# A change to a kernel

A Trainium2 kernel in Tile. Each change is traced through the code before it is run; then its result is given, and at the end why.

## The inputs

The reference program's inputs, by name, type and shape:

~~~text
r_batch_user: int32 [16384, 69]
r_batch_label: int32 [16384, 1]
L0_rec_emb: float32 [100001, 96]
L0_rec_W1: float32 [384, 64]
L0_rec_b1: float32 [64]
L0_rec_a1: float32 [64]
L0_rec_W2: float32 [64, 16]
L0_rec_b2: float32 [16]
L0_rec_W3: float32 [16, 1]
L0_rec_b3: float32 [1]
L0_rec_Wf1: float32 [1056, 200]
L0_rec_bf1: float32 [200]
L0_rec_af1: float32 [200]
L0_rec_Wf2: float32 [200, 80]
L0_rec_bf2: float32 [80]
L0_rec_af2: float32 [80]
L0_rec_Wf3: float32 [80, 1]
L0_rec_bf3: float32 [1]
L0_rec_window: float32 [10, 69]
~~~

## The kernel

This version passes the check below.

~~~python
from contextlib import ExitStack
import numpy as np
import concourse.bass as bass
import concourse.tile as tile
from concourse import mybir
from concourse._compat import with_exitstack
from concourse.masks import make_identity
F32 = mybir.dt.float32
BF16 = mybir.dt.bfloat16
I32 = mybir.dt.int32
AF = mybir.ActivationFunctionType
ALU = mybir.AluOpType
PSUM = bass.MemoryType.PSUM
P = 128
B, F, E, G = 16384, 69, 96, 10
ITEM_NUM = 100000
H1, H2 = 64, 16
D1, D2 = 200, 80
DH = D1 // 2
BLK = 128
NT = BLK * F // P
NBLK = B // BLK
NB = 8
NIT = NBLK // NB
NS = 9
S_DICE = float(1.0 / np.sqrt(1.0 + 1e-9))
S_BN = float(1.0 / np.sqrt(1.0 + 1e-5))
CHUNKS = [list(range(4 * k, 4 * k + 4)) for k in range(16)] + [[64, 65, 66], [67, 68]]
NCH = len(CHUNKS)
S0 = [min(c[0] * P // F, BLK - NS) for c in CHUNKS]
GROUPS = [(0, 43), (43, 86), (86, 128)]
def first_sample(t):
    return t * P // F
def last_sample(t):
    return (t * P + P - 1) // F
def sample_rows():
    rows = np.zeros((NS, BLK * F), np.float32)
    for ch, s0 in zip(CHUNKS, S0):
        at = np.arange(ch[0] * P, (ch[-1] + 1) * P)
        rows[at // F - s0, at] = 1.0
    return rows
def tile_samples():
    at = np.arange(BLK * F)
    n = at // F - (at // P * P) // F
    return np.eye(3, dtype=np.float32)[n].reshape(NT, P, 3).transpose(1, 0, 2).copy()
@with_exitstack
def rec_kernel(
    ctx: ExitStack,
    tc: tile.TileContext,
    idx: bass.AP,
    emb: bass.AP,
    W1: bass.AP,
    b1: bass.AP,
    a1: bass.AP,
    W2T: bass.AP,
    b2: bass.AP,
    W3: bass.AP,
    b3: bass.AP,
    Wf1: bass.AP,
    bf1: bass.AP,
    af1: bass.AP,
    Wf2: bass.AP,
    bf2: bass.AP,
    af2: bass.AP,
    Wf3: bass.AP,
    bf3: bass.AP,
    wtok: bass.AP,
    rows: bass.AP,
    tsamp: bass.AP,
    out: bass.AP,
):
    nc = tc.nc
    const = ctx.enter_context(tc.tile_pool(name="const", bufs=1))
    ident = const.tile([P, P], F32, name="ident")
    make_identity(nc, ident)
    w1 = const.tile([E, 4, H1], F32, name="w1")
    nc.sync.dma_start(out=w1, in_=W1.rearrange("(k e) h -> e k h", e=E))
    Cq = const.tile([E, H1], F32, name="Cq")
    nc.vector.tensor_add(Cq, w1[:, 0, :], w1[:, 2, :])
    Wp = w1[:, 3, :]
    caug = [const.tile([E + NS, NCH, H1], F32, name=f"caug{i}") for i in range(2)]
    A = const.tile([E, H1], F32, name="A")
    nc.vector.tensor_sub(A, w1[:, 1, :], w1[:, 2, :])
    for c in caug:
        nc.vector.tensor_copy(c[0:E], A.rearrange("e (o h) -> e o h", o=1).to_broadcast([E, NCH, H1]))
    b1r = const.tile([E + NS, 1, H1], F32, name="b1r")
    nc.sync.dma_start(
        out=b1r[E : E + NS], in_=b1.rearrange("(o q h) -> o q h", o=1, q=1).to_broadcast([NS, 1, H1])
    )
    uT = []
    for k, ch in enumerate(CHUNKS):
        n = len(ch) * P
        t = const.tile([E + NS, n], F32, name=f"uT{k}")
        nc.sync.dma_start(out=t[E : E + NS, :], in_=rows[:, ch[0] * P : ch[0] * P + n])
        uT.append(t)
    def column(ap, name, n, copies=1):
        t = const.tile([n * copies, 1], F32, name=name)
        for i in range(copies):
            nc.sync.dma_start(out=t[i * n : (i + 1) * n, :], in_=ap.rearrange("(n o) -> n o", o=1))
        return t
    def one_minus(t, name):
        r = const.tile(list(t.shape), F32, name=name)
        nc.vector.tensor_scalar(r, t, -1.0, 1.0, ALU.mult, ALU.add)
        return r
    a1c = column(a1, "a1c", H1, 2)
    na1c = one_minus(a1c, "na1c")
    w2t = const.tile([H2, 2, H1], F32, name="w2t")
    for i in range(2):
        nc.sync.dma_start(out=w2t[:, i, :], in_=W2T)
    w3 = const.tile([H2, 1], F32, name="w3")
    nc.sync.dma_start(out=w3, in_=W3)
    b2c = column(b2, "b2c", H2)
    b3r = const.tile([P, 1], F32, name="b3r")
    nc.sync.dma_start(out=b3r, in_=b3.rearrange("(o n) -> o n", o=1).to_broadcast([P, 1]))
    b2m = const.tile([H2, P], F32, name="b2m")
    nc.vector.tensor_copy(b2m, b2c.to_broadcast([H2, P]))
    v2 = const.tile([P, 2], F32, name="v2")
    nc.vector.memset(v2, 0.0)
    bb = const.tile([P, 1], F32, name="bb")
    R = const.tile([P, NT, 3 * G], F32, name="R")
    wf1 = const.tile([E, G + 1, D1], F32, name="wf1")
    nc.scalar.dma_start(out=wf1, in_=Wf1.rearrange("(k e) n -> e k n", e=E))
    wf2 = const.tile([DH, 2, D2], F32, name="wf2")
    nc.scalar.dma_start(out=wf2, in_=Wf2.rearrange("(k e) n -> e k n", e=DH))
    wf3 = const.tile([D2, 1], F32, name="wf3")
    nc.scalar.dma_start(out=wf3, in_=Wf3)
    bf1c = [column(bf1[i * DH : (i + 1) * DH], f"bf1c{i}", DH) for i in range(2)]
    af1c = [column(af1[i * DH : (i + 1) * DH], f"af1c{i}", DH) for i in range(2)]
    bf2c = column(bf2, "bf2c", D2)
    af2c = column(af2, "af2c", D2)
    bf3c = column(bf3, "bf3c", 1)
    naf1c = [one_minus(t, f"naf1c{i}") for i, t in enumerate(af1c)]
    naf2c = one_minus(af2c, "naf2c")
    sbf1 = []
    for i in range(2):
        t = const.tile([DH, 1], F32, name=f"sbf1_{i}")
        nc.vector.tensor_scalar_mul(t, bf1c[i], S_BN)
        sbf1.append(t)
    sbf2 = const.tile([D2, 1], F32, name="sbf2")
    nc.vector.tensor_scalar_mul(sbf2, bf2c, S_BN)
    zrow = const.tile([1, 512], BF16, name="zrow")
    nc.vector.memset(zrow, 0.0)
    with tc.tile_pool(name="prep", bufs=1) as prep, tc.tile_pool(name="prep_ps", bufs=1, space=PSUM) as pps:
        wt = prep.tile([P, NT, 1, G], F32, name="wt")
        nc.scalar.dma_start(out=wt.rearrange("p t o g -> p t (o g)"), in_=wtok)
        ts = prep.tile([P, NT, 3, 1], F32, name="ts")
        nc.scalar.dma_start(out=ts.rearrange("p t k o -> p t (k o)"), in_=tsamp)
        nc.vector.tensor_tensor(
            R.rearrange("p t (k g) -> p t k g", k=3),
            wt.to_broadcast([P, NT, 3, G]),
            ts.to_broadcast([P, NT, 3, G]),
            ALU.mult,
        )
        pv = pps.tile([P, 1], F32, name="pv")
        nc.tensor.matmul(pv, w2t.rearrange("a i h -> a (i h)"), w3, start=True, stop=True)
        for i in range(2):
            nc.vector.tensor_copy(v2[i * H1 : (i + 1) * H1, i : i + 1], pv[i * H1 : (i + 1) * H1, :])
        pb = pps.tile([P, 1], F32, name="pb")
        nc.tensor.matmul(pb, b2m, w3, start=True, stop=True)
        nc.vector.tensor_add(bb, pb, b3r)
    ipool = ctx.enter_context(tc.tile_pool(name="ipool", bufs=1))
    upool = ctx.enter_context(tc.tile_pool(name="upool", bufs=10))
    bpool = ctx.enter_context(tc.tile_pool(name="bpool", bufs=2))
    cpool = ctx.enter_context(tc.tile_pool(name="cpool", bufs=3))
    ps_tr = ctx.enter_context(tc.tile_pool(name="ps_tr", bufs=2, space=PSUM))
    ps_h = ctx.enter_context(tc.tile_pool(name="ps_h", bufs=2, space=PSUM))
    ps_acc = ctx.enter_context(tc.tile_pool(name="ps_acc", bufs=2, space=PSUM))
    ps_m = ctx.enter_context(tc.tile_pool(name="ps_m", bufs=2, space=PSUM))
    def gather(dst, index):
        nc.gpsimd.indirect_dma_start(
            out=dst,
            out_offset=None,
            in_=emb,
            in_offset=bass.IndirectOffsetOnAxis(ap=index, axis=0),
        )
    def block_head(bi, ids):
        q = bpool.tile([P, E], F32, tag="q", name=f"q{bi}")
        gather(q, ids[:, NB * NT + bi : NB * NT + bi + 1])
        pq = ps_m.tile([E, BLK], F32, tag="m", name=f"pq{bi}")
        nc.tensor.transpose(pq, q, ident)
        qT = bpool.tile([E, BLK], F32, tag="qT", name=f"qT{bi}")
        nc.vector.tensor_copy(qT, pq)
        per = 6
        for k0 in range(0, NCH, per):
            pc = ps_m.tile([P, per, H1], F32, tag="m", name=f"pc{bi}_{k0}")
            for k in range(per):
                s0 = S0[k0 + k]
                nc.tensor.matmul(pc[E : E + NS, k, :], qT[:, s0 : s0 + NS], Cq, start=True, stop=True)
            nc.vector.tensor_tensor(
                caug[bi % 2][E : E + NS, k0 : k0 + per, :],
                pc[E : E + NS],
                b1r[E : E + NS].to_broadcast([NS, per, H1]),
                ALU.add,
            )
        return qT
    def times_q(dst, src, t0, n, qT):
        at = 0
        while at < n:
            s, r = divmod(t0 + at, F)
            if r == 0 and n - at >= F:
                m = (n - at) // F
                nc.vector.tensor_tensor(
                    dst[:, at : at + m * F].rearrange("e (m f) -> e m f", f=F),
                    src[:, at : at + m * F].rearrange("e (m f) -> e m f", f=F),
                    qT[:, s : s + m].rearrange("e (m o) -> e m o", o=1).to_broadcast([E, m, F]),
                    ALU.mult,
                )
                at += m * F
            else:
                m = min(F - r, n - at)
                nc.vector.tensor_tensor(
                    dst[:, at : at + m],
                    src[:, at : at + m],
                    qT[:, s : s + 1].to_broadcast([E, m]),
                    ALU.mult,
                )
                at += m
    def pair_part1(bi, pr, ids, qT):
        name = f"{bi}_{pr}"
        u = upool.tile([P, 8, E], F32, tag="u", name=f"u{name}")
        ph = ps_h.tile([P, 512], F32, tag="h", name=f"ph{name}")
        sizes = []
        for j in range(2):
            k = 2 * pr + j
            ch = CHUNKS[k]
            n = len(ch) * P
            sizes.append(n)
            ptr = ps_tr.tile([E, 512], F32, tag="tr", name=f"ptr{name}_{j}")
            for i, t in enumerate(ch):
                gather(u[:, 4 * j + i, :], ids[:, bi * NT + t : bi * NT + t + 1])
                nc.tensor.transpose(ptr[:, i * P : (i + 1) * P], u[:, 4 * j + i, :], ident)
            nc.scalar.copy(uT[k][0:E, :], ptr[:, 0:n])
            quT = cpool.tile([E, 512], F32, tag="quT", name=f"quT{name}_{j}")
            times_q(quT, uT[k][0:E, :], ch[0] * P, n, qT)
            o = ph[j * H1 : (j + 1) * H1, 0:n]
            nc.tensor.matmul(o, caug[bi % 2][:, k, :], uT[k], start=True, stop=False)
            nc.tensor.matmul(o, Wp, quT[:, 0:n], start=False, stop=True)
        y = cpool.tile([P, 512], F32, tag="y", name=f"y{name}")
        g = cpool.tile([P, 512], F32, tag="g", name=f"g{name}")
        if sizes[0] == sizes[1]:
            parts = [(0, P, sizes[0])]
        else:
            parts = [(0, H1, sizes[0]), (H1, P, sizes[1])]
        for lo, hi, n in parts:
            gs = g[lo:hi, 0:n]
            nc.scalar.activation(gs, ph[lo:hi, 0:n], AF.Sigmoid, scale=S_DICE)
            nc.scalar.activation(gs, gs, AF.Identity, bias=a1c[lo:hi], scale=na1c[lo:hi])
            nc.vector.tensor_mul(y[lo:hi, 0:n], ph[lo:hi, 0:n], gs)
        return u, y
    def pair_part2(bi, pr, mask, u, y, acc):
        name = f"{bi}_{pr}"
        chs = CHUNKS[2 * pr], CHUNKS[2 * pr + 1]
        patt = ps_m.tile([P, 2, 4], F32, tag="m", name=f"patt{name}")
        for i in range(len(chs[0])):
            cols = slice(i * P, (i + 1) * P)
            if i < len(chs[1]):
                nc.tensor.matmul(patt[:, :, i], y[:, cols], v2, start=True, stop=True)
            else:
                nc.tensor.matmul(patt[:, 0, i : i + 1], y[0:H1, cols], v2[0:H1, 0:1], start=True, stop=True)
        w = cpool.tile([P, 2, 4], F32, tag="w", name=f"w{name}")
        rw = cpool.tile([P, 2, 4, 3 * G], F32, tag="rw", name=f"rw{name}")
        full = len(chs[0]) == len(chs[1]) == 4
        for lo, hi in [(0, 2)] if full else [(0, 1), (1, 2)]:
            t0, nt = chs[lo][0], sum(len(c) for c in chs[lo:hi])
            m = nt // (hi - lo)
            ws = w[:, lo:hi, 0:m]
            nc.vector.scalar_tensor_tensor(
                ws,
                patt[:, lo:hi, 0:m],
                bb,
                mask[:, bi * NT + t0 : bi * NT + t0 + nt].rearrange("p (j i) -> p j i", i=m),
                ALU.add,
                ALU.mult,
            )
            nc.vector.tensor_tensor(
                rw[:, lo:hi, 0:m, :],
                R[:, t0 : t0 + nt, :].rearrange("p (j i) g -> p j i g", i=m),
                ws.rearrange("p j (i o) -> p j i o", o=1).to_broadcast([P, hi - lo, m, 3 * G]),
                ALU.mult,
            )
        for j in range(2):
            for i, t in enumerate(chs[j]):
                lo, hi = first_sample(t), last_sample(t) + 1
                for gi, (a, b) in enumerate(GROUPS):
                    x, z = max(lo, a), min(hi, b)
                    if x >= z:
                        continue
                    if gi not in acc:
                        acc[gi] = ps_acc.tile([E, 512], F32, tag="acc", name=f"acc{bi}_{gi}")
                        nc.tensor.matmul(
                            acc[gi][:, 0 : (b - a) * G], zrow[:, 0:E], zrow[:, 0 : (b - a) * G], start=True, stop=False
                        )
                    last = z == b and t == ((b * F - 1) // P)
                    nc.tensor.matmul(
                        acc[gi][:, (x - a) * G : (z - a) * G],
                        u[:, 4 * j + i, :],
                        rw[:, j, i, (x - lo) * G : (z - lo) * G],
                        start=False,
                        stop=last,
                    )
                    if last:
                        nc.vector.tensor_copy(
                            acc["pooled"][:, :, a:b].rearrange("e g s -> e s g"),
                            acc[gi][:, 0 : (b - a) * G].rearrange("e (s g) -> e s g", g=G),
                        )
    def top_net(bi, pooled, qT, res):
        x1 = bpool.tile([DH, 2, BLK], F32, tag="x1", name=f"x1_{bi}")
        g1 = bpool.tile([DH, 2, BLK], F32, tag="g1", name=f"g1_{bi}")
        p1 = ps_m.tile([DH, 2, BLK], F32, tag="m", name=f"p1_{bi}")
        for i in range(2):
            for k in range(G + 1):
                nc.tensor.matmul(
                    p1[:, i, :],
                    wf1[:, k, i * DH : (i + 1) * DH],
                    pooled[:, k, :] if k < G else qT,
                    start=(k == 0),
                    stop=(k == G),
                )
        for i in range(2):
            nc.vector.tensor_scalar(x1[:, i, :], p1[:, i, :], S_BN, sbf1[i], ALU.mult, ALU.add)
        nc.scalar.activation(g1, x1, AF.Sigmoid, scale=S_DICE)
        for i in range(2):
            nc.scalar.activation(g1[:, i, :], g1[:, i, :], AF.Identity, bias=af1c[i], scale=naf1c[i])
        nc.vector.tensor_mul(x1, x1, g1)
        x2 = bpool.tile([D2, BLK], F32, tag="x2", name=f"x2_{bi}")
        g2 = bpool.tile([D2, BLK], F32, tag="g2", name=f"g2_{bi}")
        p2 = ps_m.tile([D2, BLK], F32, tag="m", name=f"p2_{bi}")
        for i in range(2):
            nc.tensor.matmul(p2, wf2[:, i, :], x1[:, i, :], start=(i == 0), stop=(i == 1))
        nc.vector.tensor_scalar(x2, p2, S_BN, sbf2, ALU.mult, ALU.add)
        nc.scalar.activation(g2, x2, AF.Sigmoid, scale=S_DICE)
        nc.scalar.activation(g2, g2, AF.Identity, bias=af2c, scale=naf2c)
        nc.vector.tensor_mul(x2, x2, g2)
        p3 = ps_m.tile([1, BLK], F32, tag="m", name=f"p3_{bi}")
        nc.tensor.matmul(p3, wf3, x2, start=True, stop=True)
        nc.vector.tensor_scalar(res[:, bi * BLK : (bi + 1) * BLK], p3, bf3c, None, ALU.add)
    out_v = out.rearrange("(n b) o -> n (o b)", n=NIT)
    with tc.For_i(0, NIT, 1) as it:
        ids = ipool.tile([P, NB * (NT + 1)], I32, name="ids")
        nc.sync.dma_start(out=ids, in_=idx[bass.ds(it, 1)].rearrange("o p n -> (o p) n"))
        mask = ipool.tile([P, NB * NT], F32, name="mask")
        nc.vector.tensor_scalar(mask, ids[:, 0 : NB * NT], float(ITEM_NUM), None, ALU.is_lt)
        res = ipool.tile([1, NB * BLK], F32, name="res")
        def finish(pend):
            bi, pr, u, y, acc, qT = pend
            pair_part2(bi, pr, mask, u, y, acc)
            if pr == NCH // 2 - 1:
                top_net(bi, acc["pooled"], qT, res)
        pend = None
        for bi in range(NB):
            qT = block_head(bi, ids)
            acc = {"pooled": bpool.tile([E, G, BLK], F32, tag="pooled", name=f"pooled{bi}")}
            for pr in range(NCH // 2):
                u, y = pair_part1(bi, pr, ids, qT)
                if pend is not None:
                    finish(pend)
                pend = (bi, pr, u, y, acc, qT)
        finish(pend)
        nc.sync.dma_start(out=out_v[bass.ds(it, 1)], in_=res)
def kernel(**inputs):
    import concourse.bacc as bacc
    from concourse.bass_utils import run_bass_kernel_spmd
    x = {k.removeprefix("L0_rec_").removeprefix("r_"): np.asarray(v) for k, v in inputs.items()}
    tokens = x["batch_user"].reshape(NIT, NB, NT, P).transpose(0, 3, 1, 2).reshape(NIT, P, NB * NT)
    labels = x["batch_label"].reshape(NIT, NB, BLK).transpose(0, 2, 1)
    arrays = {
        "idx": np.concatenate([tokens, labels], axis=2),
        "emb": x["emb"],
        "W1": x["W1"],
        "b1": x["b1"],
        "a1": x["a1"],
        "W2T": x["W2"].T,
        "b2": x["b2"],
        "W3": x["W3"],
        "b3": x["b3"],
        "Wf1": x["Wf1"],
        "bf1": x["bf1"],
        "af1": x["af1"],
        "Wf2": x["Wf2"],
        "bf2": x["bf2"],
        "af2": x["af2"],
        "Wf3": x["Wf3"],
        "bf3": x["bf3"],
        "wtok": np.tile(x["window"].T, (BLK, 1)).reshape(NT, P, G).transpose(1, 0, 2),
        "rows": sample_rows(),
        "tsamp": tile_samples(),
    }
    arrays = {f"in_{k}": np.ascontiguousarray(v) for k, v in arrays.items()}
    nc = bacc.Bacc("TRN2", target_bir_lowering=False, num_devices=1)
    args = [
        nc.dram_tensor(k, v.shape, mybir.dt.from_np(v.dtype), kind="ExternalInput").ap() for k, v in arrays.items()
    ]
    out = nc.dram_tensor("out_0", (B, 1), F32, kind="ExternalOutput").ap()
    with tile.TileContext(nc) as tc:
        rec_kernel(tc, *args, out)
    r = run_bass_kernel_spmd(nc, [arrays], core_ids=[0])
    return r.results[0]["out_0"]
~~~

## The check

Each version is built for the chip and then run in the instruction-level simulator with its race detector on. The run must end, and the outputs must be finite and agree with the reference within bounds. A version can fail by a data race, a semaphore race, a deadlock, NaN or inf, wrong values, a read of memory that it has not written, or a refusal by the build. The simulator fills memory that was never written with NaN and refuses most reads of bytes that still belong to an earlier tile. Tile gives a tile its slot at its first write; tiles of one tag take their slots in the order in which the code first writes them, while other ready work may be reordered; a deadlock over slots is found when the kernel is built.

## Change 1, to the kernel above

~~~diff
--- before.py
+++ after.py
@@ -22,23 +22,21 @@
 NBLK = B // BLK
 NB = 8
 NIT = NBLK // NB
-NS = 9
 S_DICE = float(1.0 / np.sqrt(1.0 + 1e-9))
 S_BN = float(1.0 / np.sqrt(1.0 + 1e-5))
 CHUNKS = [list(range(4 * k, 4 * k + 4)) for k in range(16)] + [[64, 65, 66], [67, 68]]
 NCH = len(CHUNKS)
-S0 = [min(c[0] * P // F, BLK - NS) for c in CHUNKS]
+NPR = NCH // 2
+NCOL = NB * (NT + 1)
+BUILD = {3: (0, 22), 4: (22, 43), 5: (43, 64), 6: (64, 85), 7: (85, 106), 8: (106, 128)}
 GROUPS = [(0, 43), (43, 86), (86, 128)]
 def first_sample(t):
     return t * P // F
 def last_sample(t):
     return (t * P + P - 1) // F
-def sample_rows():
-    rows = np.zeros((NS, BLK * F), np.float32)
-    for ch, s0 in zip(CHUNKS, S0):
-        at = np.arange(ch[0] * P, (ch[-1] + 1) * P)
-        rows[at // F - s0, at] = 1.0
-    return rows
+def pieces(k):
+    t0, t1 = CHUNKS[k][0] * P, (CHUNKS[k][-1] + 1) * P
+    return [(n, max(n * F, t0) - t0, min(n * F + F, t1) - t0) for n in range(t0 // F, (t1 - 1) // F + 1)]
 def tile_samples():
     at = np.arange(BLK * F)
     n = at // F - (at // P * P) // F
@@ -65,7 +63,6 @@
     Wf3: bass.AP,
     bf3: bass.AP,
     wtok: bass.AP,
-    rows: bass.AP,
     tsamp: bass.AP,
     out: bass.AP,
 ):
@@ -77,22 +74,16 @@
     nc.sync.dma_start(out=w1, in_=W1.rearrange("(k e) h -> e k h", e=E))
     Cq = const.tile([E, H1], F32, name="Cq")
     nc.vector.tensor_add(Cq, w1[:, 0, :], w1[:, 2, :])
-    Wp = w1[:, 3, :]
-    caug = [const.tile([E + NS, NCH, H1], F32, name=f"caug{i}") for i in range(2)]
-    A = const.tile([E, H1], F32, name="A")
-    nc.vector.tensor_sub(A, w1[:, 1, :], w1[:, 2, :])
-    for c in caug:
-        nc.vector.tensor_copy(c[0:E], A.rearrange("e (o h) -> e o h", o=1).to_broadcast([E, NCH, H1]))
-    b1r = const.tile([E + NS, 1, H1], F32, name="b1r")
-    nc.sync.dma_start(
-        out=b1r[E : E + NS], in_=b1.rearrange("(o q h) -> o q h", o=1, q=1).to_broadcast([NS, 1, H1])
-    )
-    uT = []
-    for k, ch in enumerate(CHUNKS):
-        n = len(ch) * P
-        t = const.tile([E + NS, n], F32, name=f"uT{k}")
-        nc.sync.dma_start(out=t[E : E + NS, :], in_=rows[:, ch[0] * P : ch[0] * P + n])
-        uT.append(t)
+    Wp = w1[:, 3:4, :]
+    A = const.tile([E, 1, H1], F32, name="A")
+    nc.vector.tensor_sub(A[:, 0, :], w1[:, 1, :], w1[:, 2, :])
+    b1b = const.tile([BLK, H1], F32, name="b1b")
+    nc.sync.dma_start(out=b1b, in_=b1.rearrange("(o h) -> o h", o=1).to_broadcast([BLK, H1]))
+    uTs = []
+    for i in range(4):
+        t = const.tile([E + 1, 1024], F32, name=f"uT{i}")
+        nc.vector.memset(t[E : E + 1, :], 1.0)
+        uTs.append(t)
     def column(ap, name, n, copies=1):
         t = const.tile([n * copies, 1], F32, name=name)
         for i in range(copies):
@@ -158,10 +149,11 @@
         pb = pps.tile([P, 1], F32, name="pb")
         nc.tensor.matmul(pb, b2m, w3, start=True, stop=True)
         nc.vector.tensor_add(bb, pb, b3r)
-    ipool = ctx.enter_context(tc.tile_pool(name="ipool", bufs=1))
+    ipool = ctx.enter_context(tc.tile_pool(name="ipool", bufs=2))
     upool = ctx.enter_context(tc.tile_pool(name="upool", bufs=10))
     bpool = ctx.enter_context(tc.tile_pool(name="bpool", bufs=2))
     cpool = ctx.enter_context(tc.tile_pool(name="cpool", bufs=3))
+    dpool = ctx.enter_context(tc.tile_pool(name="dpool", bufs=2, space=bass.MemoryType.DRAM))
     ps_tr = ctx.enter_context(tc.tile_pool(name="ps_tr", bufs=2, space=PSUM))
     ps_h = ctx.enter_context(tc.tile_pool(name="ps_h", bufs=2, space=PSUM))
     ps_acc = ctx.enter_context(tc.tile_pool(name="ps_acc", bufs=2, space=PSUM))
@@ -173,70 +165,62 @@
             in_=emb,
             in_offset=bass.IndirectOffsetOnAxis(ap=index, axis=0),
         )
-    def block_head(bi, ids):
-        q = bpool.tile([P, E], F32, tag="q", name=f"q{bi}")
+    def block_head(n, ids):
+        bi = n % NB
+        q = bpool.tile([P, E], F32, tag="q", name=f"q{n}")
         gather(q, ids[:, NB * NT + bi : NB * NT + bi + 1])
-        pq = ps_m.tile([E, BLK], F32, tag="m", name=f"pq{bi}")
+        pq = ps_m.tile([E, BLK], F32, tag="m", name=f"pq{n}")
         nc.tensor.transpose(pq, q, ident)
-        qT = bpool.tile([E, BLK], F32, tag="qT", name=f"qT{bi}")
+        qT = bpool.tile([E, BLK], F32, tag="qT", name=f"qT{n}")
         nc.vector.tensor_copy(qT, pq)
-        per = 6
-        for k0 in range(0, NCH, per):
-            pc = ps_m.tile([P, per, H1], F32, tag="m", name=f"pc{bi}_{k0}")
-            for k in range(per):
-                s0 = S0[k0 + k]
-                nc.tensor.matmul(pc[E : E + NS, k, :], qT[:, s0 : s0 + NS], Cq, start=True, stop=True)
-            nc.vector.tensor_tensor(
-                caug[bi % 2][E : E + NS, k0 : k0 + per, :],
-                pc[E : E + NS],
-                b1r[E : E + NS].to_broadcast([NS, per, H1]),
-                ALU.add,
-            )
-        return qT
-    def times_q(dst, src, t0, n, qT):
-        at = 0
-        while at < n:
-            s, r = divmod(t0 + at, F)
-            if r == 0 and n - at >= F:
-                m = (n - at) // F
-                nc.vector.tensor_tensor(
-                    dst[:, at : at + m * F].rearrange("e (m f) -> e m f", f=F),
-                    src[:, at : at + m * F].rearrange("e (m f) -> e m f", f=F),
-                    qT[:, s : s + m].rearrange("e (m o) -> e m o", o=1).to_broadcast([E, m, F]),
-                    ALU.mult,
-                )
-                at += m * F
-            else:
-                m = min(F - r, n - at)
-                nc.vector.tensor_tensor(
-                    dst[:, at : at + m],
-                    src[:, at : at + m],
-                    qT[:, s : s + 1].to_broadcast([E, m]),
-                    ALU.mult,
-                )
-                at += m
-    def pair_part1(bi, pr, ids, qT):
-        name = f"{bi}_{pr}"
-        u = upool.tile([P, 8, E], F32, tag="u", name=f"u{name}")
-        ph = ps_h.tile([P, 512], F32, tag="h", name=f"ph{name}")
-        sizes = []
+        pc = ps_m.tile([BLK, H1], F32, tag="m", name=f"pc{n}")
+        nc.tensor.matmul(pc, qT, Cq, start=True, stop=True)
+        c = bpool.tile([BLK, H1], F32, tag="c", name=f"c{n}")
+        nc.vector.tensor_add(c, pc, b1b)
+        cd = dpool.tile([BLK, H1], F32, tag="cd", name=f"cd{n}")
+        nc.sync.dma_start(out=cd, in_=c)
+        M = bpool.tile([E + 1, BLK, H1], F32, tag="M", name=f"M{n}")
+        nc.sync.dma_start(out=M[E : E + 1], in_=cd.rearrange("(o n) h -> o n h", o=1))
+        return qT, M
+    def build(qT, M, a, b):
+        m = M[0:E, a:b, :]
+        nc.vector.tensor_tensor(
+            m,
+            Wp.to_broadcast([E, b - a, H1]),
+            qT[:, a:b].rearrange("e (m o) -> e m o", o=1).to_broadcast([E, b - a, H1]),
+            ALU.mult,
+        )
+        nc.vector.tensor_tensor(m, m, A.to_broadcast([E, b - a, H1]), ALU.add)
+    def fetch(i, bi, pr, ids):
+        u = upool.tile([P, 8, E], F32, tag="u", name=f"u{i}")
+        uT = uTs[i % len(uTs)]
         for j in range(2):
-            k = 2 * pr + j
-            ch = CHUNKS[k]
+            ch = CHUNKS[2 * pr + j]
+            ptr = ps_tr.tile([E, 512], F32, tag="tr", name=f"ptr{i}_{j}")
+            for k, t in enumerate(ch):
+                gather(u[:, 4 * j + k, :], ids[:, bi * NT + t : bi * NT + t + 1])
+                nc.tensor.transpose(ptr[:, k * P : (k + 1) * P], u[:, 4 * j + k, :], ident)
             n = len(ch) * P
-            sizes.append(n)
-            ptr = ps_tr.tile([E, 512], F32, tag="tr", name=f"ptr{name}_{j}")
-            for i, t in enumerate(ch):
-                gather(u[:, 4 * j + i, :], ids[:, bi * NT + t : bi * NT + t + 1])
-                nc.tensor.transpose(ptr[:, i * P : (i + 1) * P], u[:, 4 * j + i, :], ident)
-            nc.scalar.copy(uT[k][0:E, :], ptr[:, 0:n])
-            quT = cpool.tile([E, 512], F32, tag="quT", name=f"quT{name}_{j}")
-            times_q(quT, uT[k][0:E, :], ch[0] * P, n, qT)
-            o = ph[j * H1 : (j + 1) * H1, 0:n]
-            nc.tensor.matmul(o, caug[bi % 2][:, k, :], uT[k], start=True, stop=False)
-            nc.tensor.matmul(o, Wp, quT[:, 0:n], start=False, stop=True)
-        y = cpool.tile([P, 512], F32, tag="y", name=f"y{name}")
-        g = cpool.tile([P, 512], F32, tag="g", name=f"g{name}")
+            nc.scalar.copy(uT[0:E, j * 512 : j * 512 + n], ptr[:, 0:n])
+        return u
+    def hidden(i, pr, M):
+        uT = uTs[i % len(uTs)]
+        ph = ps_h.tile([P, 512], F32, tag="h", name=f"ph{i}")
+        both = [pieces(2 * pr), pieces(2 * pr + 1)]
+        for n in range(max(map(len, both))):
+            for j in range(2):
+                if n < len(both[j]):
+                    s, a, b = both[j][n]
+                    nc.tensor.matmul(
+                        ph[j * H1 : (j + 1) * H1, a:b],
+                        M[:, s, :],
+                        uT[:, j * 512 + a : j * 512 + b],
+                        start=True,
+                        stop=True,
+                    )
+        y = cpool.tile([P, 512], F32, tag="y", name=f"y{i}")
+        g = cpool.tile([P, 512], F32, tag="g", name=f"g{i}")
+        sizes = [len(CHUNKS[2 * pr + j]) * P for j in range(2)]
         if sizes[0] == sizes[1]:
             parts = [(0, P, sizes[0])]
         else:
@@ -246,9 +230,8 @@
             nc.scalar.activation(gs, ph[lo:hi, 0:n], AF.Sigmoid, scale=S_DICE)
             nc.scalar.activation(gs, gs, AF.Identity, bias=a1c[lo:hi], scale=na1c[lo:hi])
             nc.vector.tensor_mul(y[lo:hi, 0:n], ph[lo:hi, 0:n], gs)
-        return u, y
-    def pair_part2(bi, pr, mask, u, y, acc):
-        name = f"{bi}_{pr}"
+        return y
+    def attend(name, bi, pr, mask, y):
         chs = CHUNKS[2 * pr], CHUNKS[2 * pr + 1]
         patt = ps_m.tile([P, 2, 4], F32, tag="m", name=f"patt{name}")
         for i in range(len(chs[0])):
@@ -278,6 +261,9 @@
                 ws.rearrange("p j (i o) -> p j i o", o=1).to_broadcast([P, hi - lo, m, 3 * G]),
                 ALU.mult,
             )
+        return rw
+    def pool(name, pr, u, rw, acc):
+        chs = CHUNKS[2 * pr], CHUNKS[2 * pr + 1]
         for j in range(2):
             for i, t in enumerate(chs[j]):
                 lo, hi = first_sample(t), last_sample(t) + 1
@@ -286,7 +272,7 @@
                     if x >= z:
                         continue
                     if gi not in acc:
-                        acc[gi] = ps_acc.tile([E, 512], F32, tag="acc", name=f"acc{bi}_{gi}")
+                        acc[gi] = ps_acc.tile([E, 512], F32, tag="acc", name=f"acc{name}_{gi}")
                         nc.tensor.matmul(
                             acc[gi][:, 0 : (b - a) * G], zrow[:, 0:E], zrow[:, 0 : (b - a) * G], start=True, stop=False
                         )
@@ -335,28 +321,52 @@
         nc.tensor.matmul(p3, wf3, x2, start=True, stop=True)
         nc.vector.tensor_scalar(res[:, bi * BLK : (bi + 1) * BLK], p3, bf3c, None, ALU.add)
     out_v = out.rearrange("(n b) o -> n (o b)", n=NIT)
-    with tc.For_i(0, NIT, 1) as it:
-        ids = ipool.tile([P, NB * (NT + 1)], I32, name="ids")
-        nc.sync.dma_start(out=ids, in_=idx[bass.ds(it, 1)].rearrange("o p n -> (o p) n"))
-        mask = ipool.tile([P, NB * NT], F32, name="mask")
-        nc.vector.tensor_scalar(mask, ids[:, 0 : NB * NT], float(ITEM_NUM), None, ALU.is_lt)
-        res = ipool.tile([1, NB * BLK], F32, name="res")
-        def finish(pend):
-            bi, pr, u, y, acc, qT = pend
-            pair_part2(bi, pr, mask, u, y, acc)
-            if pr == NCH // 2 - 1:
-                top_net(bi, acc["pooled"], qT, res)
-        pend = None
-        for bi in range(NB):
-            qT = block_head(bi, ids)
-            acc = {"pooled": bpool.tile([E, G, BLK], F32, tag="pooled", name=f"pooled{bi}")}
-            for pr in range(NCH // 2):
-                u, y = pair_part1(bi, pr, ids, qT)
-                if pend is not None:
-                    finish(pend)
-                pend = (bi, pr, u, y, acc, qT)
-        finish(pend)
-        nc.sync.dma_start(out=out_v[bass.ds(it, 1)], in_=res)
+    def load_ids(it):
+        ids = ipool.tile([P, NCOL], I32, tag="ids", name=f"ids{it}")
+        nc.sync.dma_start(out=ids, in_=idx[it : it + 1].rearrange("o p n -> (o p) n"))
+        return ids
+    rounds, blocks, steps = {}, {}, []
+    def round_of(n):
+        it = n // NB
+        if it not in rounds:
+            ids = load_ids(it)
+            mask = ipool.tile([P, NB * NT], F32, tag="mask", name=f"mask{it}")
+            nc.vector.tensor_scalar(mask, ids[:, 0 : NB * NT], float(ITEM_NUM), None, ALU.is_lt)
+            rounds[it] = ids, mask, ipool.tile([1, NB * BLK], F32, tag="res", name=f"res{it}")
+        return rounds[it]
+    blocks[0] = block_head(0, round_of(0)[0])
+    for a, b in BUILD.values():
+        build(*blocks[0], a, b)
+    total = NBLK * NPR
+    us, ys, rws, accs = {}, {}, {}, {}
+    for i in range(total + 3):
+        if i < total:
+            n, pr = divmod(i, NPR)
+            if pr == 1 and n + 1 < NBLK:
+                round_of(n + 1)
+            if pr == 2 and n + 1 < NBLK:
+                blocks[n + 1] = block_head(n + 1, round_of(n + 1)[0])
+            if pr in BUILD and n + 1 < NBLK:
+                build(*blocks[n + 1], *BUILD[pr])
+        if 0 <= i - 1 < total:
+            n, pr = divmod(i - 1, NPR)
+            ys[i - 1] = hidden(i - 1, pr, blocks[n][1])
+        if 0 <= i - 2 < total:
+            n, pr = divmod(i - 2, NPR)
+            rws[i - 2] = attend(i - 2, n % NB, pr, round_of(n)[1], ys.pop(i - 2))
+        if 0 <= i - 3 < total:
+            n, pr = divmod(i - 3, NPR)
+            if pr == 0:
+                accs[n] = {"pooled": bpool.tile([E, G, BLK], F32, tag="pooled", name=f"pooled{n}")}
+            pool(n, pr, us.pop(i - 3), rws.pop(i - 3), accs[n])
+            if pr == NPR - 1:
+                res = round_of(n)[2]
+                top_net(n % NB, accs.pop(n)["pooled"], blocks.pop(n)[0], res)
+                if n % NB == NB - 1:
+                    nc.sync.dma_start(out=out_v[n // NB : n // NB + 1], in_=res)
+        if i < total:
+            n, pr = divmod(i, NPR)
+            us[i] = fetch(i, n % NB, pr, round_of(n)[0])
 def kernel(**inputs):
     import concourse.bacc as bacc
     from concourse.bass_utils import run_bass_kernel_spmd
@@ -382,7 +392,6 @@
         "Wf3": x["Wf3"],
         "bf3": x["bf3"],
         "wtok": np.tile(x["window"].T, (BLK, 1)).reshape(NT, P, G).transpose(1, 0, 2),
-        "rows": sample_rows(),
         "tsamp": tile_samples(),
     }
     arrays = {f"in_{k}": np.ascontiguousarray(v) for k, v in arrays.items()}
~~~

### Trace

1. The hunks in order.
   - Constants: `NS`, `S0` and `sample_rows` go. `NPR` = 18 // 2 = 9, `NCOL` = 8*70 = 560, `BUILD` and `pieces` come. The argument `rows` goes.
   - Constants on chip: `caug`, `b1r` and per-chunk `uT` go. `Wp` and `A` become [96,1,64], and `b1b` [128,64] and four `uTs` [97,1024] come.
   - Pools: `ipool` gets 2 bufs, and `dpool` in DRAM gets 2.
   - `block_head`: tag "m" for `pq` and `pc`, tags "qT", "c", "cd", "M". `build` fills `M[0:E]`.
   - `pair_part1` is split into `fetch` and `hidden`, and `pair_part2` into `attend` and `pool`.
   - The `For_i` loop becomes a static software pipeline of 128*9 + 3 = 1155 trips, with lags 1, 2 and 3.
   - The host array `rows` goes.

2. Arguments. `arrays` loses "rows" at the position where the signature loses it, so `*args` still lines up: `wtok`, `tsamp`, `out`. This closes.

3. SBUF space, because `M` is large.
   - `const`: ident 512, w1 1024, Cq, A and b1b 768, uTs 16384, w2t and b2m 1024, R 8280, wf1 8800, wf2 640, zrow 1024, and under 1 KiB of columns. About 39 KB.
   - `ipool`: 2*(2240+2208+4096) = 17088.
   - `upool`: 30720.
   - `bpool`: 2*(384+512+256+32768+5120+1024+1024+512+512) = 84224.
   - `cpool`: 3*(2048+2048+32+960) = 15264.
   - The sum is near 187 KB. The SBUF page of the Trainium skill gives about 208 KiB usable, so it fits by more than 20 KB. PSUM is 2+2+2+2 = 8 banks, with `prep_ps` closed earlier.

4. Who writes row 96 and the rest of `uTs` and `M`? `nc.vector.memset(t[E : E + 1, :], 1.0)` writes row 96 of all 1024 columns. Rows 0:96 come from `nc.scalar.copy(uT[0:E, j * 512 : j * 512 + n], ptr[:, 0:n])`. Row 96 of `M` comes from the DMA of `cd`, one 32768-byte run in one partition. Rows 0:96 come from `build`: ranges 0-22, 22-43, 43-64, 64-85, 85-106 and 106-128 cover all 128 samples. The last is emitted at pr 8 of block n, and the first `hidden` of block n+1 runs at i = 9(n+1)+1, later. No byte is left unwritten.

5. Values in `hidden`. The sum is u·(q*Wp + A) + (q·Cq + b1), the old formula. `pieces(0)` gives samples 0..7, the last being (7, 483, 512). `pieces(17)` starts at 67*128 = 8576 and gives samples 124..127. Segments are disjoint columns that tile the chunk, each with `start=True, stop=True`. Does the second start spoil the first? The PSUM page of the Trainium skill says a start clears bits, not data, and nothing here accumulates later. The halves j=0 and j=1 lie in partitions 0-63 and 64-127 and both use K=97 rows, so they are different column tiles of the same row span. Values hold.

6. `uTs` reuse. `fetch(i)` writes slot i % 4, `hidden` reads it one trip later, and `fetch(i+4)` comes well afterwards. These are tracked accesses of one tile. The tag "u" needs at most 4 live against 10 bufs. The tags "y" and "rw" need 2 against 3. Closed.

7. Tag "M": `block_head(n+1)` runs at i = 9n+2 and wants the slot of M(n-1). The last reader of M(n-1) is `hidden(9(n-1)+8)`, emitted at i = 9n, two trips earlier. Closed.

8. Tag "qT", same test with 2 bufs. Readers of qT(n-1) are `pc`, `build` and also `top_net`, through `pooled[:, k, :] if k < G else qT`. `top_net(n-1)` is emitted when i-3 = 9(n-1)+8, so at i = 9n+2. That is the very trip of `block_head(n+1)`. Inside the trip, `blocks[n + 1] = block_head(...)` stands above the `if 0 <= i - 3 < total` part.
   With numbers: i = 11, n = 1, pr = 2. qT0 was written before the loop and qT1 at i = 2, so both slots are held. `nc.vector.tensor_copy(qT, pq)` for qT2 needs the slot of qT0. qT0 is released only after the k = 10 matmuls of `top_net(0)` at the end of trip 11.

9. Can `top_net(0)` be moved ahead of that copy? Other ready work may be reordered, and `top_net(0)` reads pooled0, qT0 and constants, none from block 2. So the question turns on its own slots. Its first tile is `p1 = ps_m.tile(..., tag="m")`. The first writes of tag "m" in trip 11 go: pq2, pc2, patt9, then p1, p2, p3 of block 0. First writes in one tag keep code order, so p1 cannot be written before pc2.
   pc2 is first written by `nc.tensor.matmul(pc, qT, Cq, start=True, stop=True)`, which reads qT2. The ring is: qT2 waits for the release of qT0; that waits for the k = 10 matmuls into p1; p1 waits in tag order for pc2; pc2 waits for qT2.

10. Does an earlier trip or a spare slot break the ring? Tag "qT" lives in `bpool` with `bufs=2`, and only qT0 and qT1 precede qT2. No other line gives up qT0 earlier, and `blocks.pop(n)` is only a Python dictionary action. A plain program-order schedule also stalls: the Vector copy waits on a PE matmul queued behind the pc2 matmul. Trip 2 has no ring, since qT1 takes the free second slot. The first ring is at trip 11, and it is present on every allowed order.

11. The rest, briefly. Tag "pooled" is first written inside `pool` at lag 3, after the earlier `top_net` of two blocks before. `ids` and `mask` of round it+2 are first written long after the last use of round it. `res` is first written in `top_net`. `cd` is a tracked DRAM tile written by one DMA and read by the next. None of these changes the finding.

12. Weighing. Space, operands, values and the row-96 writes all close. The one fault is the slot ring among qT2, pc2, p1 and qT0. It is fixed by the code order and two buffers, not by timing, and slot deadlocks are detected when the kernel is built, ahead of any simulated value. The forecast is a deadlock at the build.

Verdict before the run: it deadlocks (chance of passing: 5 in 100).

### Result

The version deadlocked.

~~~text
DeadlockException: Deadlock detected!
Tile ids2_11543 (needed by I-11544, InstDMACopy from kernel.py::326) is waiting for a slot of tag 'ids' of pool 'ipool' (bufs=2); all of that tag's slots are held by ids0_179, ids1_5481.
Tile qT2_1022 (needed by I-1023, InstTensorCopy from kernel.py::175) is waiting for a slot of tag 'qT' of pool 'bpool' (bufs=2); all of that tag's slots are held by qT0_190, qT1_314.
Tile acc1_2_1593 (needed by I-1594, InstMatmult from kernel.py::276) is waiting for a slot of tag 'acc' of pool 'ps_acc' (bufs=2); all of that tag's slots are held by acc1_0_1185, acc1_1_1354.
Tile y12_1252 (needed by I-1256, InstTensorTensor from kernel.py::232) is waiting for a slot of tag 'y' of pool 'cpool' (bufs=3); all of that tag's slots are held by y10_1050, y11_1170, y9_956.
Tile ph14_1396 (needed by I-1397, InstMatmult from kernel.py::214) is waiting for a slot of tag 'h' of pool 'ps_h' (bufs=2); all of that tag's slots are held by ph12_1234, ph13_1313.
Tile u19_1736 (needed by I-1740, InstDMACopy from kernel.py::162) is waiting for a slot of tag 'u' of pool 'upool' (bufs=10); all of that tag's slots are held by u10_979, u11_1113, u12_1195, u13_1274, u14_1357, u15_1436, u16_1514, u17_1597, u18_1659, u9_902.
Tile q5_3287 (needed by I-3290, InstDMACopy from kernel.py::162) is waiting for a slot of tag 'q' of pool 'bpool' (bufs=2); all of that tag's slots are held by q3_1773, q4_2530.
If the tiles on a line above must be live at the same time, raise bufs= for their tag or give some of them another tag.
  line 403, in kernel: with tile.TileContext(nc) as tc:
~~~

## Trying a fix

Steps 8 and 9 found this: `qT2_1022` waits for a slot of tag 'qT' with `bufs=2`, held by `qT0_190` and `qT1_314`. `top_net(0)` reads qT0 after `block_head(2)` in trip 11. Three samples' blocks overlap, so a third slot supplies what is missing.

~~~diff
--- before.py
+++ after.py
@@ -153,4 +153,5 @@
     upool = ctx.enter_context(tc.tile_pool(name="upool", bufs=10))
     bpool = ctx.enter_context(tc.tile_pool(name="bpool", bufs=2))
+    qpool = ctx.enter_context(tc.tile_pool(name="qpool", bufs=3))
     cpool = ctx.enter_context(tc.tile_pool(name="cpool", bufs=3))
     dpool = ctx.enter_context(tc.tile_pool(name="dpool", bufs=2, space=bass.MemoryType.DRAM))
@@ -172,5 +173,5 @@
         pq = ps_m.tile([E, BLK], F32, tag="m", name=f"pq{n}")
         nc.tensor.transpose(pq, q, ident)
-        qT = bpool.tile([E, BLK], F32, tag="qT", name=f"qT{n}")
+        qT = qpool.tile([E, BLK], F32, tag="qT", name=f"qT{n}")
         nc.vector.tensor_copy(qT, pq)
         pc = ps_m.tile([BLK, H1], F32, tag="m", name=f"pc{n}")
~~~

With 3 slots, qT(n+1) takes that of qT(n-2), whose `top_net` was emitted at trip 9n-7, before trip 9n+2. Every other tag named also finds its old slot's last use earlier in code order, so no second ring is seen. Space grows by 512 bytes per partition on about 187 KB. The remaining risk is a value, race or size fault in the long unrolled program, which has not yet run. Chance of passing: 88 in 100.

The patched version passed the check.

The run confirms that a third qT slot lets the build finish and that nothing was hidden behind the ring; the patched version was not run on a chip. The patch cures the fault. It adds no order, keeps the whole change and gives up 512 bytes per partition. The code shows another place: the `block_head` call of `pr` = 2 could stand below the `pool` and `top_net` part, with two slots; that placing was not run.

## Why change 1 failed

The stated rule on slots decides the case: tiles of one tag are first written in code order, so `top_net` cannot pass a `block_head` that stands above it, because both write tag "m". Before the change two slots were enough. `finish` ran `top_net` of block bi-2 in the `pr` = 0 trip of block bi-1, eight trips before `block_head(bi)`.

On a chip. The build stops while the instructions are being ordered, so no program exists and nothing reaches a chip.

The trace in hindsight. The forecast was right, and steps 8 and 9 decided it. The failing run leaves steps 4 and 5 untested; the patched version, which keeps those lines and passed, settles them for the simulator.

To carry over. When a loop is turned into a software pipeline that starts a block's head before an older block's tail, count for each tag how many tiles are live at the head, including a late reader such as `top_net`, and check whether any tile that the tail must write before its last read of the old slot stands, in a shared tag, behind one that needs the new slot.
